# A change to a kernel

A Trainium2 kernel in Tile for eight cores. Each change is traced through the code before it is run; then its result is given, and at the end why.

## The inputs

From the reference program:

~~~python
kernel_name = 'mk_sandwich_d1_jaxref_r4_7fc7d1'
_drawn_inputs = setup_float32
def setup_float32(seed: int=0):
    np.random.seed(seed)
    _w = jnp.asarray
    def _L0_attn_setup():
        import jax, jax.numpy as jnp
        import numpy as np
        B, S, D = (2, 512, 256)
        H = 16
        HD = D // H
        SCALE = HD ** (-0.5)
        key = jax.random.key(0)
        ks = jax.random.split(key, 9)
        init = lambda k, shape: jax.random.normal(k, shape, dtype=jnp.float32) * (1.0 / np.sqrt(shape[-1]))
        return {'x': jax.random.normal(ks[0], (B, S, D), dtype=jnp.float32), 'wq': init(ks[1], (D, D)), 'bq': jnp.zeros((D,), jnp.float32), 'wk': init(ks[2], (D, D)), 'bk': jnp.zeros((D,), jnp.float32), 'wv': init(ks[3], (D, D)), 'bv': jnp.zeros((D,), jnp.float32), 'wo': init(ks[4], (D, D)), 'bo': jnp.zeros((D,), jnp.float32)}
    _L0_attn_in = _L0_attn_setup()
    def _L0_ffn_setup():
        import jax, jax.numpy as jnp
        import numpy as np
        TOP_K = 2
        key = jax.random.key(0)
        ks = jax.random.split(key, 6)
        B, S, D, E = (8, 1024, 256, 8)
        s = 1.0 / np.sqrt(D)
        return {'x': jax.random.normal(ks[0], (B, S, D), dtype=jnp.float32), 'Wr': jax.random.normal(ks[1], (D, E), dtype=jnp.float32) * s, 'br': jnp.zeros((E,), dtype=jnp.float32), 'W1': jax.random.normal(ks[2], (E, D, D), dtype=jnp.float32) * s, 'b1': jnp.zeros((E, D), dtype=jnp.float32), 'W2': jax.random.normal(ks[3], (E, D, D), dtype=jnp.float32) * s, 'b2': jnp.zeros((E, D), dtype=jnp.float32)}
    _L0_ffn_in = _L0_ffn_setup()
    _d = {'L0_attn_x': _L0_attn_in['x'], 'L0_attn_wq': _L0_attn_in['wq'], 'L0_attn_bq': _L0_attn_in['bq'], 'L0_attn_wk': _L0_attn_in['wk'], 'L0_attn_bk': _L0_attn_in['bk'], 'L0_attn_wv': _L0_attn_in['wv'], 'L0_attn_bv': _L0_attn_in['bv'], 'L0_attn_wo': _L0_attn_in['wo'], 'L0_attn_bo': _L0_attn_in['bo'], 'L0_ffn_Wr': _L0_ffn_in['Wr'], 'L0_ffn_br': _L0_ffn_in['br'], 'L0_ffn_W1': _L0_ffn_in['W1'], 'L0_ffn_b1': _L0_ffn_in['b1'], 'L0_ffn_W2': _L0_ffn_in['W2'], 'L0_ffn_b2': _L0_ffn_in['b2']}
    _x0 = _d['L0_attn_x']
    _d['L0_attn_x'] = jax.random.normal(jax.random.fold_in(jax.random.key(0), 1), (4, 2048, 256), dtype=_x0.dtype)
    del _x0
    return _d
def setup_float32(seed=0):
    import zlib
    import numpy as np
    out = dict(_drawn_inputs(seed))
    spreads = {'L0_attn_bq': (0.0, 0.1),
     'L0_attn_bk': (0.0, 0.1),
     'L0_attn_bv': (0.0, 0.1),
     'L0_attn_bo': (0.0, 0.1),
     'L0_ffn_br': (0.0, 0.1),
     'L0_ffn_b1': (0.0, 0.1),
     'L0_ffn_b2': (0.0, 0.1)}
    factors = {}
    for name, (base, spread) in spreads.items():
        noise = np.random.default_rng([zlib.crc32(name.encode()), seed]).standard_normal(out[name].shape)
        drawn = base * np.exp(spread * noise) if base else spread * noise
        out[name] = jnp.asarray(drawn.astype(out[name].dtype))
    for name, factor in factors.items():
        out[name] = (out[name] * factor).astype(out[name].dtype)
    return out
def setup_inputs():
    return {k: jnp.asarray(v).astype(jnp.bfloat16) for k, v in setup_float32(0).items()}
~~~

## The kernel

This version passes the check below.

~~~python
import contextlib
from collections import deque
import ml_dtypes
import numpy as np
import concourse.bass as bass
import concourse.tile as tile
from concourse import mybir
from concourse.masks import make_identity
BF = mybir.dt.bfloat16
F32 = mybir.dt.float32
U32 = mybir.dt.uint32
ACTF = mybir.ActivationFunctionType
ALU = mybir.AluOpType
PSUM = bass.MemoryType.PSUM
ENG = mybir.EngineType
D = 256
H = 16
NU = 8
EPS = 1e-5
SBANKS = 3
SEGMENTS = [[0], [1, 2, 3, 4], [5, 6, 7]]
PHASES = [[0, 1, 2, 3, 4, 5], [6], [7]]
SENDS = [[0, 1, 2, 3, 4, 5], [6, 7]]
BIG = 3.0e38
def input_shard_spec():
    return {"L0_attn_x": (("core_a", "core_b"), None, None)}
def score_tiles():
    tiles, rot = [], 0
    for seg in SEGMENTS:
        streams = []
        for r in range(4):
            pieces = []
            for u in seg:
                for g in range(4):
                    pieces.append((u, 2 * u, 4 * g + r, 128, 0))
                for g in range(4):
                    pieces.append((u, 2 * u + 1, 4 * g + r, 64, 64))
                for j in range(2 * u):
                    for g in range(4):
                        pieces.append((u, j, 4 * g + r, 128, 0))
            banks, cur, used = [], [], 0
            for pc in pieces:
                if used + pc[3] > 512:
                    banks.append(cur)
                    cur, used = [], 0
                cur.append((used, pc))
                used += pc[3]
            banks.append(cur)
            streams.append(banks)
        order = []
        for i in range(max(len(s) for s in streams)):
            for r in range(4):
                if i < len(streams[r]):
                    order.append((r, streams[r][i]))
        tiles += [order[i : i + SBANKS] for i in range(0, len(order), SBANKS)]
    return tiles
def kernel(tc, ins, outs):
    nc = tc.nc
    out = outs[0]
    xs = ins["L0_attn_x"][0]
    with contextlib.ExitStack() as st:
        const = st.enter_context(tc.tile_pool(name="const", bufs=1))
        work = st.enter_context(tc.tile_pool(name="work", bufs=3))
        ppool = st.enter_context(tc.tile_pool(name="ppool", bufs=6))
        ps_s = st.enter_context(tc.tile_pool(name="ps_s", bufs=2, space=PSUM))
        ps_o = st.enter_context(tc.tile_pool(name="ps_o", bufs=1, space=PSUM))
        ps_m = st.enter_context(tc.tile_pool(name="ps_m", bufs=1, space=PSUM))
        st.enter_context(tc.manual_schedule(engines={ENG.PE, ENG.Activation, ENG.DVE, ENG.Pool}))
        xw = [const.tile([128, 2, D], BF, name=f"xw{i}") for i in range(8)]
        def load_x(i):
            src = xs[256 * i : 256 * i + 256, :]
            nc.sync.dma_start(out=xw[i][:], in_=src.rearrange("(j q) d -> q j d", q=128))
        wraw = {nm: const.tile([128, 2, D], BF, name=nm) for nm in ("wq", "wk", "wv", "wo")}
        def load_w(eng, nm):
            eng.dma_start(out=wraw[nm][:], in_=ins[f"L0_attn_{nm}"].rearrange("(k p) n -> p k n", p=128))
        braw = const.tile([1, 2, D], BF, name="braw")
        bv_bc = const.tile([128, D], BF, name="bv_bc")
        bo_bc = const.tile([128, D], BF, name="bo_bc")
        xown = const.tile([128, NU, D], BF, name="xown")
        x0row = const.tile([1, D], BF, name="x0row")
        wr_b = const.tile([128, 2, 8], BF, name="wr_b")
        br_b = const.tile([1, 8], BF, name="br_b")
        maskc = const.tile([128, 64], BF, name="maskc")
        load_w(nc.scalar, "wk")
        load_x(0)
        load_w(nc.sync, "wq")
        nc.gpsimd.dma_start(out=braw[:, 0, :], in_=ins["L0_attn_bq"][None, :])
        nc.gpsimd.dma_start(out=braw[:, 1, :], in_=ins["L0_attn_bk"][None, :])
        load_x(1)
        load_w(nc.sync, "wv")
        nc.sync.dma_start(out=bv_bc[:], in_=ins["L0_attn_bv"][None, :].to_broadcast([128, D]))
        k_ = np.arange(128)[:, None]
        q_ = np.arange(64)[None, :]
        mtab = np.stack([np.where(k_ <= q_, BIG, 0.0), np.where(k_ - 64 <= q_, BIG, 0.0)])
        mtab = nc.inline_tensor(mtab.astype(ml_dtypes.bfloat16), name="mtab")
        p_pe = nc.tensor.partition_id() % 2
        p_sp = nc.sync.partition_id() % 2
        nc.sync.dma_start(out=maskc[:], in_=mtab[bass.ds(p_sp, 1), :, :].rearrange("a p o -> p (a o)"))
        for i in range(2, 8):
            load_x(i)
        for v in range(2):
            src = xs.rearrange("(u s) d -> s u d", s=256)[bass.ds(p_sp * 64 + 128 * v, 64), :, :]
            nc.sync.dma_start(out=xown[64 * v : 64 * v + 64, :, :], in_=src)
        load_w(nc.sync, "wo")
        nc.sync.dma_start(out=bo_bc[:], in_=ins["L0_attn_bo"][None, :].to_broadcast([128, D]))
        nc.sync.dma_start(out=x0row[:], in_=xs[0:1, :])
        nc.sync.dma_start(out=wr_b[:], in_=ins["L0_ffn_Wr"].rearrange("(k p) n -> p k n", p=128))
        nc.sync.dma_start(out=br_b[:], in_=ins["L0_ffn_br"][None, :])
        one1 = const.tile([1, 1], F32, name="one1")
        nc.vector.memset(one1[:], 1.0)
        actw = const.tile([1, 1], F32, name="actw")
        nc.scalar.activation(actw[:], one1[:], ACTF.Exp)
        zer = const.tile([128, 512], BF, name="zer")
        nc.vector.memset(zer[:], 0.0)
        wpad = {nm: const.tile([128, 2, 4, 4, 32], BF, name=nm + "p") for nm in ("wk", "wq")}
        nc.vector.memset(wpad["wk"][:], 0.0)
        nc.vector.memset(wpad["wq"][:], 0.0)
        brow = const.tile([1, 2, 4, 4, 32], BF, name="brow")
        nc.gpsimd.memset(brow[:], 0.0)
        nc.gpsimd.memset(brow[:, 1, :, :, 16:17], 1.0)
        mhalf = const.tile([128, 8], F32, name="mhalf")
        nc.gpsimd.memset(mhalf[:], -0.5)
        one1b = const.tile([1, 1], BF, name="one1b")
        nc.gpsimd.memset(one1b[:], 1.0)
        ident = const.tile([128, 128], BF, name="ident")
        make_identity(nc, ident[:])
        idle = ps_s.tile([128, SBANKS, 512], F32, name="s_ps", tag="s")
        def dummy(n):
            for i in range(n):
                nc.tensor.matmul(idle[:, 0, :], lhsT=zer[:, 0:128], rhs=zer[:], start=True, stop=True)
        dummy(9)
        for i, nm in ((1, "wk"), (0, "wq")):
            for kd in range(2):
                nc.scalar.copy(
                    wpad[nm][:, kd, :, :, 0:16],
                    wraw[nm][:, kd, :].rearrange("p (g h e) -> p g h e", g=4, h=4),
                )
            nc.scalar.copy(
                brow[:, i, :, :, 0:16], braw[:, i, :].rearrange("o (g h e) -> o g h e", g=4, h=4)
            )
        bqk = const.tile([128, 2, 4], F32, name="bqk")
        def bias_cols():
            bps = ps_m.tile([128, 8], F32, name="bps", tag="m")
            for i in range(2):
                for g in range(4):
                    nc.tensor.matmul(
                        bps[:, i * 4 + g : i * 4 + g + 1],
                        lhsT=brow[:, i, g, :, :].rearrange("o h e -> o (h e)"),
                        rhs=one1b[:],
                        start=True,
                        stop=True,
                    )
            nc.vector.tensor_copy(bqk[:].rearrange("p a g -> p (a g)"), bps[:])
        def rstd_of(mv, n, eps=EPS):
            P = mv.shape[0]
            ve = work.tile([P, n], F32, name="ve", tag=f"ve{P}_{n}")
            rs = work.tile([P, n], F32, name="rs", tag=f"rs{P}_{n}")
            nc.gpsimd.tensor_scalar(ve[:], mv[:, :, 1], eps, None, ALU.add)
            nc.gpsimd.tensor_tensor(rs[:], ve[:], mhalf[0:P, 0:n], ALU.pow)
            return rs
        def stats(src_list):
            P = src_list[0].shape[0]
            n = len(src_list)
            mv = work.tile([P, n, 2], F32, name="mv", tag=f"mv{P}_{n}")
            for i, s in enumerate(src_list):
                bs = work.tile([P, 6], F32, name="bs", tag=f"bs{P}")
                nc.vector.bn_stats(bs[:], s)
                nc.vector.bn_aggr(mv[:, i, :], bs[:])
            return mv
        startup = [True, 0]
        def misc(shape, dt, name):
            startup[1] ^= 1
            if startup[0] and startup[1]:
                return ps_o.tile(shape, dt, name=name, tag="o")
            return ps_m.tile(shape, dt, name=name, tag="m")
        KT = [const.tile([128, 4, 256], BF, name=f"KT{i}") for i in range(8)]
        QT = [const.tile([128, 4, 128], BF, name=f"QT{i}") for i in range(8)]
        VA = [const.tile([128, 2, H, 32], BF, name=f"VA{i}") for i in range(8)]
        def project(i):
            mv = stats([xw[i][:, 0, :], xw[i][:, 1, :]])
            rs = rstd_of(mv, 2)
            yield 2, 0
            xn = work.tile([128, 2, D], BF, name="xn")
            for t in range(2):
                nc.vector.tensor_scalar(
                    xn[:, t, :], xw[i][:, t, :], mv[:, t, 0:1], rs[:, t : t + 1], ALU.subtract, ALU.mult
                )
            nc.gpsimd.memset(VA[i][:, :, :, 16:32], 1.0)
            yield 1, 1.0
            tp = misc([128, 2, 256], BF, "tp")
            for kd in range(2):
                for t in range(2):
                    nc.tensor.transpose(
                        tp[:, kd, t * 128 : t * 128 + 128], xn[:, t, kd * 128 : kd * 128 + 128], ident[:]
                    )
            xT = work.tile([128, 2, 256], BF, name="xT")
            nc.vector.tensor_copy(xT[:], tp[:])
            own = xT[:].rearrange("p k (t v q) -> p k t v q", t=2, v=2)
            yield 1, 1.1
            def k_mm(kp, g):
                for kd in range(2):
                    nc.tensor.matmul(
                        kp,
                        lhsT=wpad["wk"][:, kd, g, :, :].rearrange("p h e -> p (h e)"),
                        rhs=xT[:, kd, :],
                        start=kd == 0,
                        stop=kd == 1,
                    )
            def q_mm(qp):
                for g in range(4):
                    for kd in range(2):
                        nc.tensor.matmul(
                            qp[:, g, :].rearrange("p (t q) -> p t q", t=2),
                            lhsT=wpad["wq"][:, kd, g, :, :].rearrange("p h e -> p (h e)"),
                            rhs=own[:, kd, :, bass.ds(p_pe, 1), :].rearrange("p t a q -> p t (a q)"),
                            start=kd == 0,
                            stop=kd == 1,
                        )
            def k_evac(kp, g0, ng):
                nc.vector.tensor_tensor(
                    KT[i][:, g0 : g0 + ng, :],
                    kp,
                    bqk[:, 1, g0 : g0 + ng].unsqueeze(2).to_broadcast([128, ng, 256]),
                    ALU.add,
                )
            def q_evac(qp):
                nc.vector.tensor_tensor(
                    QT[i][:], qp, bqk[:, 0, :].unsqueeze(2).to_broadcast([128, 4, 128]), ALU.add
                )
            if i == 0:
                s = ps_s.tile([128, SBANKS, 512], F32, name="s_ps", tag="s")
                kp = s[:, 1:3, :].rearrange("p a (b t) -> p (a b) t", b=2)
                for g in (2, 3, 0, 1):
                    k_mm(kp[:, g, :], g)
                qp = s[:, 0, :].rearrange("p (g q) -> p g q", g=4)
                q_mm(qp)
                k_evac(kp[:, 2:4, :], 2, 2)
                for g in range(2):
                    nc.scalar.activation(
                        KT[i][:, g, :], kp[:, g, :], ACTF.Identity, bias=bqk[:, 1, g : g + 1]
                    )
                q_evac(qp)
            else:
                qp = misc([128, 4, 128], F32, "qp")
                q_mm(qp[:])
                q_evac(qp[:])
                for gp in range(2):
                    yield 1, 1.2
                    kp = misc([128, 2, 256], F32, "kp")
                    for g2 in range(2):
                        k_mm(kp[:, g2, :], gp * 2 + g2)
                    k_evac(kp[:], gp * 2, 2)
            yield 1, 1.2
            vp = misc([128, 2, 256], F32, "vp")
            for t in range(2):
                for kd in range(2):
                    nc.tensor.matmul(
                        vp[:, t, :],
                        lhsT=xT[:, kd, t * 128 : t * 128 + 128],
                        rhs=wraw["wv"][:, kd, :],
                        start=kd == 0,
                        stop=kd == 1,
                    )
            nc.vector.tensor_tensor(
                VA[i][:, :, :, 0:16],
                vp[:].rearrange("p t (h e) -> p t h e", h=H),
                bv_bc[:].rearrange("p (h e) -> p h e", h=H).unsqueeze(1).to_broadcast([128, 2, H, 16]),
                ALU.add,
            )
        W1 = [const.tile([128, 2, D], BF, name=f"W1_{k}") for k in range(2)]
        W2 = [const.tile([128, 2, D], BF, name=f"W2_{k}") for k in range(2)]
        b1c = const.tile([128, 2, 2], BF, name="b1c")
        b1f = const.tile([128, 2, 2], F32, name="b1f")
        b2r = const.tile([128, 2, D], BF, name="b2r")
        b2s = const.tile([128, D], F32, name="b2s")
        def cols_of(row):
            ps = ps_m.tile([128, 2], F32, name="colp", tag="m")
            for k in range(2):
                nc.tensor.matmul(
                    ps[:, k : k + 1], lhsT=row[:, k * 128 : k * 128 + 128], rhs=one1[:], start=True, stop=True
                )
            c = work.tile([128, 2], F32, name="colc")
            nc.vector.tensor_copy(c[:], ps[:])
            return c
        def row_times(cols, w, n):
            ps = ps_m.tile([1, n], F32, name="rowp", tag="m")
            for k in range(2):
                nc.tensor.matmul(ps[:], lhsT=cols[:, k : k + 1], rhs=w[:, k, :], start=k == 0, stop=k == 1)
            return ps
        def route():
            wv32 = const.tile([128, 2, D], F32, name="wv32")
            wo32 = const.tile([128, 2, D], F32, name="wo32")
            wr32 = const.tile([128, 2, 8], F32, name="wr32")
            nc.gpsimd.tensor_copy(wv32[:], wraw["wv"][:])
            nc.gpsimd.tensor_copy(wo32[:], wraw["wo"][:])
            nc.gpsimd.tensor_copy(wr32[:], wr_b[:])
            mv = stats([x0row[:]])
            rs = rstd_of(mv, 1)
            yield 2, 0
            xn0 = work.tile([1, D], F32, name="lnrow")
            nc.vector.tensor_scalar(xn0[:], x0row[:], mv[:, 0, 0:1], rs[:, 0:1], ALU.subtract, ALU.mult)
            yield 3, 0.7
            c = cols_of(xn0)
            yield 2, 0.7
            v0 = work.tile([1, D], F32, name="v0")
            nc.vector.tensor_tensor(v0[:], row_times(c, wv32, D)[:], bv_bc[0:1, :], ALU.add)
            yield 2, 0.7
            c = cols_of(v0)
            yield 2, 0.7
            y0 = work.tile([1, D], F32, name="y0")
            nc.vector.tensor_tensor(y0[:], row_times(c, wo32, D)[:], bo_bc[0:1, :], ALU.add)
            yield 1, 0
            mv = stats([y0[:]])
            rs = rstd_of(mv, 1)
            yield 2, 0
            l0 = work.tile([1, D], F32, name="lnrow")
            nc.vector.tensor_scalar(l0[:], y0[:], mv[:, 0, 0:1], rs[:, 0:1], ALU.subtract, ALU.mult)
            x1 = work.tile([1, D], F32, name="x10")
            nc.vector.tensor_tensor(x1[:], l0[:], x0row[:], ALU.add)
            mv = stats([x1[:]])
            rs = rstd_of(mv, 1)
            yield 2, 0
            l1 = work.tile([1, D], F32, name="lnrow")
            nc.vector.tensor_scalar(l1[:], x1[:], mv[:, 0, 0:1], rs[:, 0:1], ALU.subtract, ALU.mult)
            yield 3, 0.7
            c = cols_of(l1)
            yield 2, 0.7
            sc = work.tile([1, 8], F32, name="sc")
            nc.vector.tensor_tensor(sc[:], row_times(c, wr32, 8)[:], br_b[:], ALU.add)
            mx = work.tile([1, 8], F32, name="mx")
            ix = const.tile([1, 8], U32, name="ix")
            nc.vector.max_with_indices(mx[:], ix[:], sc[:])
            for k in range(2):
                e = nc.values_load(ix[0:1, k : k + 1], engines=[ENG.SP], min_val=0, max_val=7)
                nc.sync.dma_start(
                    out=W1[k][:],
                    in_=ins["L0_ffn_W1"][bass.ds(e, 1), :, :].rearrange("a (k p) n -> p (a k) n", p=128),
                )
                nc.sync.dma_start(
                    out=W2[k][:],
                    in_=ins["L0_ffn_W2"][bass.ds(e, 1), :, :].rearrange("a (k p) n -> p (a k) n", p=128),
                )
                nc.sync.dma_start(
                    out=b1c[:, k, :],
                    in_=ins["L0_ffn_b1"][bass.ds(e, 1), :].rearrange("a (k p) -> p (a k)", p=128),
                    allow_slow_non_contiguous=True,
                )
                nc.sync.dma_start(
                    out=b2r[:, k, :], in_=ins["L0_ffn_b2"][bass.ds(e, 1), :].to_broadcast([128, D])
                )
            yield 5, 0
            nc.gpsimd.tensor_copy(b1f[:], b1c[:])
            nc.gpsimd.tensor_tensor(b2s[:], b2r[:, 0, :], b2r[:, 1, :], ALU.add)
        tiles = score_tiles()
        nt = len(tiles)
        onat = [const.tile([128, D], BF, name=f"onat{u}") for u in range(NU)]
        npieces = [sum(1 for tl in tiles for _, b in tl for _, pc in b if pc[0] == u) for u in range(NU)]
        need_pair = [max(pc[0] for _, b in tl for _, pc in b) for tl in tiles]
        def emit_qk(t):
            ps = ps_s.tile([128, SBANKS, 512], F32, name="s_ps", tag="s")
            n = max(len(b) for _, b in tiles[t])
            for s in range(n):
                for bi, (r, bank) in enumerate(tiles[t]):
                    if s < len(bank):
                        off, (u, j, h, w, q0) = bank[s]
                        g = h // 4
                        nc.tensor.matmul(
                            ps[:, bi, off : off + w],
                            lhsT=KT[j // 2][32 * r : 32 * r + 32, g, (j % 2) * 128 : (j % 2) * 128 + 128],
                            rhs=QT[u][32 * r : 32 * r + 32, g, q0 : q0 + w],
                            start=True,
                            stop=True,
                        )
            return ps
        def emit_exp(t, ps):
            pt = ppool.tile([128, SBANKS, 512], BF, name="pt")
            fills = [sum(pc[3] for _, pc in bank) for _, bank in tiles[t]]
            if all(f == fills[0] for f in fills):
                nb, f = len(fills), fills[0]
                nc.scalar.activation(pt[:, 0:nb, 0:f], ps[:, 0:nb, 0:f], ACTF.Exp, scale=0.25)
            else:
                for bi, f in enumerate(fills):
                    nc.scalar.activation(pt[:, bi, 0:f], ps[:, bi, 0:f], ACTF.Exp, scale=0.25)
            return pt
        def emit_mask(t, pt):
            runs = []
            for bi, (r, bank) in enumerate(tiles[t]):
                mine_, i = [], 0
                while i < len(bank):
                    off, (u, j, h, w, q0) = bank[i]
                    n = 1
                    while i + n < len(bank) and bank[i + n][1][3] == w and bank[i + n][1][1] == j:
                        n += 1
                    if j >= 2 * u:
                        mine_.append((off, n, w))
                    i += n
                runs.append(mine_)
            if all(x == runs[0] for x in runs):
                todo = [(0, len(runs), x) for x in runs[0]]
            else:
                todo = [(bi, 1, x) for bi, xs_ in enumerate(runs) for x in xs_]
            for bi, nb, (off, n, w) in todo:
                v = pt[:, bi : bi + nb, off : off + n * w].rearrange("p b (n w) -> p b n w", w=w)[:, :, :, 0:64]
                m = maskc[:].unsqueeze(1).unsqueeze(1).to_broadcast([128, nb, n, 64])
                nc.vector.tensor_tensor(v, v, m, ALU.min)
        oacc = {}
        done = [0] * NU
        avq = deque()
        def emit_av(upto):
            while avq and avq[0][0] <= upto:
                cur = min(e[4][0] for e in avq)
                todo = [e for e in avq if e[0] <= upto and e[4][0] == cur]
                for e in todo:
                    avq.remove(e)
                    t, pt, bi, off, (u, j, h, w, q0) = e
                    if u not in oacc:
                        oacc[u] = ps_o.tile([128, H, 32], F32, name="oacc", tag="o")
                    nc.tensor.matmul(
                        oacc[u][q0 : q0 + w, h, :],
                        lhsT=pt[:, bi, off : off + w],
                        rhs=VA[j // 2][:, j % 2, h, :],
                        start=done[u] == 0,
                        stop=done[u] == npieces[u] - 1,
                        skip_group_check=True,
                    )
                    done[u] += 1
                if done[cur] < npieces[cur]:
                    return None
                return cur
            return None
        def normalise(u):
            rc = work.tile([128, H], F32, name="rc")
            nc.vector.reciprocal(rc[:], oacc[u][:, :, 16])
            nc.vector.tensor_tensor(
                onat[u][:].rearrange("p (h e) -> p h e", h=H),
                oacc[u][:, :, 0:16],
                rc[:].unsqueeze(2).to_broadcast([128, H, 16]),
                ALU.mult,
            )
        x1 = [const.tile([128, D], F32, name=f"x1_{u}") for u in range(NU)]
        phase_of = {u: (i, ph.index(u)) for i, ph in enumerate(PHASES) for u in ph}
        hin = [const.tile([128, 2, 128 * len(ph)], BF, name=f"hin{i}") for i, ph in enumerate(PHASES)]
        def transpose2(src, dst):
            tp = ps_m.tile([128, 2, 128], BF, name="tp2", tag="m")
            for k in range(2):
                nc.tensor.transpose(tp[:, k, :], src[:, k * 128 : k * 128 + 128], ident[:])
            nc.vector.tensor_copy(dst, tp[:])
        def post_attn(u):
            oT = work.tile([128, 2, 128], BF, name="oT")
            transpose2(onat[u], oT[:])
            yield 1, 0.9
            ap = ps_m.tile([128, D], F32, name="ap", tag="m")
            for k in range(2):
                nc.tensor.matmul(ap[:], lhsT=oT[:, k, :], rhs=wraw["wo"][:, k, :], start=k == 0, stop=k == 1)
            z = work.tile([128, D], F32, name="z")
            nc.vector.tensor_tensor(z[:], ap[:], bo_bc[:], ALU.add)
            mv = stats([z[:]])
            rs = rstd_of(mv, 1)
            yield 1, 0
            zn = work.tile([128, D], F32, name="zn")
            nc.vector.tensor_scalar(zn[:], z[:], mv[:, 0, 0:1], rs[:, 0:1], ALU.subtract, ALU.mult)
            nc.vector.tensor_tensor(x1[u][:], zn[:], xown[:, u, :], ALU.add)
            mv2 = stats([x1[u][:]])
            rs2 = rstd_of(mv2, 1)
            yield 1, 0
            xn1 = work.tile([128, D], BF, name="xn1")
            nc.vector.tensor_scalar(xn1[:], x1[u][:], mv2[:, 0, 0:1], rs2[:, 0:1], ALU.subtract, ALU.mult)
            yield 2, 0.8
            i, ui = phase_of[u]
            transpose2(xn1, hin[i][:, :, ui * 128 : ui * 128 + 128])
        every = [const.tile([128, 8, len(ph), D], BF, name=f"ev{i}") for i, ph in enumerate(SENDS)]
        mine = [const.tile([128, len(ph), D], BF, name=f"mine{i}") for i, ph in enumerate(SENDS)]
        send_of = {u: (i, ph.index(u)) for i, ph in enumerate(SENDS) for u in ph}
        hT = [const.tile([128, 4, 128 * len(ph)], BF, name=f"hT{i}") for i, ph in enumerate(PHASES)]
        def ffn_up(i):
            nc.scalar.activation(actw[:], one1[:], ACTF.Gelu)
            n = 128 * len(PHASES[i])
            per = min(4, (SBANKS * 512) // n)
            for m0 in range(0, 4, per):
                s = ps_s.tile([128, SBANKS, 512], F32, name="s_ps", tag="s")
                flat = s[:].rearrange("p a b -> p (a b)")
                for km in range(m0, m0 + per):
                    k, m = km // 2, km % 2
                    c = 0
                    while c < n:
                        pos = (km - m0) * n + c
                        w = min(n - c, 512 - pos % 512)
                        for kd in range(2):
                            nc.tensor.matmul(
                                flat[:, pos : pos + w],
                                lhsT=W1[k][:, kd, m * 128 : m * 128 + 128],
                                rhs=hin[i][:, kd, c : c + w],
                                start=kd == 0,
                                stop=kd == 1,
                            )
                        c += w
                for km in range(m0, m0 + per):
                    k, m = km // 2, km % 2
                    pos = (km - m0) * n
                    nc.scalar.activation(
                        hT[i][:, km, :], flat[:, pos : pos + n], ACTF.Gelu, bias=b1f[:, k, m : m + 1]
                    )
        def ffn_down(i):
            last = i == len(PHASES) - 1
            def apply(z, mv, rs, u):
                si, ui = send_of[u]
                zn = work.tile([128, D], F32, name="zn")
                nc.vector.tensor_scalar(zn[:], z[:], mv[:, 0, 0:1], rs[:, 0:1], ALU.subtract, ALU.mult)
                (nc.vector if last else nc.gpsimd).tensor_tensor(mine[si][:, ui, :], zn[:], x1[u][:], ALU.add)
            prev = None
            for ui, u in enumerate(PHASES[i]):
                fp = ps_m.tile([128, D], F32, name="fp", tag="m")
                for km in range(4):
                    nc.tensor.matmul(
                        fp[:],
                        lhsT=hT[i][:, km, ui * 128 : ui * 128 + 128],
                        rhs=W2[km // 2][:, km % 2, :],
                        start=km == 0,
                        stop=km == 3,
                    )
                z = work.tile([128, D], F32, name="z")
                nc.vector.tensor_tensor(z[:], fp[:], b2s[:], ALU.add)
                if prev:
                    apply(*prev)
                mv = stats([z[:]])
                prev = (z, mv, rstd_of(mv, 1, eps=4 * EPS), u)
                yield 1, (1.0 if ui + 1 < len(PHASES[i]) else 0)
            apply(*prev)
        outv = out.rearrange("b (u v p i) d -> p v i b u d", u=8, v=2, p=2)
        def gather(i):
            ph = SENDS[i]
            u0, nu = ph[0], len(ph)
            with tc.collective(
                replica_groups=[list(range(8))], shared_outs=[every[i][:]], sems=1
            ) as cc:
                (recv,) = cc.sems
                inc = cc.remote_dma_broadcast_einops(
                    every[i][:].rearrange("p r u d -> p r (u d)"),
                    mine[i][:].rearrange("p u d -> p (u d)"),
                    remote_sem=recv,
                    repeat="R p f -> S p R f",
                )
                cc.wait_inc(recv, inc, acquire=[every[i][:]])
            src = every[i][:].rearrange("p (b a) u d -> a p b u d", a=2)
            for v in range(2):
                for a in range(2):
                    o, f = outv[a, v, :, :, u0 : u0 + nu, :], src[a, 64 * v : 64 * v + 64]
                    if nu <= 4:
                        for k in range(nu):
                            (nc.scalar if a else nc.sync).dma_start(out=o[:, :, k, :], in_=f[:, :, k, :])
                    else:
                        for b in range(4):
                            nc.sync.dma_start(out=o[:, b], in_=f[:, b])
        p0, p1 = project(0), project(1)
        next(p0)
        next(p0)
        dummy(1)
        next(p0)
        bias_cols()
        next(p1)
        dummy(2)
        next(p0)
        next(p1)
        next(p1)
        scores, pts = {}, {}
        def issue_exp(t):
            pts[t] = emit_exp(t, scores.pop(t))
            for bi, (r, bank) in enumerate(tiles[t]):
                for off, pc in bank:
                    avq.append((t, pts[t], bi, off, pc))
        scores[0] = emit_qk(0)
        issue_exp(0)
        for _ in p0:
            pass
        LAG = 3
        misc_free = [0.0]
        class Side:
            def __init__(self, task, at, cost, prio, kind):
                self.task, self.at, self.cost, self.prio, self.kind = task, at, cost, prio, kind
                self.steps = 0
            def step(self, t):
                self.steps += 1
                if self.cost:
                    misc_free[0] = max(misc_free[0], t) + self.cost
                try:
                    gap, self.cost = next(self.task)
                    self.at = t + gap
                    return True
                except StopIteration:
                    return False
        side = [Side(project(i), 0 if i == 2 else 1, 0, 0.1 * i, ("pair", i)) for i in range(2, 8)]
        side.insert(0, Side(p1, 0, 1.1, 0, ("pair", 1)))
        side[0].steps = 3
        side.append(Side(route(), 20, 0, 3, ("route",)))
        phase_done = {i: 0 for i in range(len(PHASES))}
        up_next = 0
        sends_done = {i: 0 for i in range(len(SENDS))}
        def finished(e, t):
            side.remove(e)
            if e.kind[0] == "post":
                phase_done[phase_of[e.kind[1]][0]] += 1
            elif e.kind[0] == "down":
                for u in PHASES[e.kind[1]]:
                    si = send_of[u][0]
                    sends_done[si] += 1
                    if sends_done[si] == len(SENDS[si]):
                        gather(si)
        def force(pair, steps, t):
            for e in list(side):
                if e.kind[0] == "pair" and e.kind[1] <= pair:
                    while e.steps < steps:
                        if not e.step(t):
                            finished(e, t)
                            break
        t, ended = 0, None
        while t < nt or avq or side or ended is not None:
            if 1 <= t <= nt:
                emit_mask(t - 1, pts[t - 1])
            if t + 1 < nt:
                force(need_pair[t + 1], 6, t)
                scores[t + 1] = emit_qk(t + 1)
            if t == LAG:
                startup[0] = False
            if 0 <= t - LAG < nt:
                force(need_pair[t - LAG], 99, t)
            if ended is not None:
                normalise(ended)
                side.append(Side(post_attn(ended), max(t + 1, 38), 0.8, 2 if ended < 7 else 1, ("post", ended)))
            ended = emit_av(t - LAG if t < nt else nt)
            if ended is not None and t >= nt:
                normalise(ended)
                side.append(Side(post_attn(ended), t, 0.8, 1, ("post", ended)))
                ended = None
            active = [e for e in side if e.kind[0] == "pair"][:2] + [e for e in side if e.kind[0] != "pair"]
            ran_misc = False
            for e in sorted(active, key=lambda e: (e.cost == 0, e.prio)):
                if e.at > t:
                    continue
                if e.cost and (ran_misc or misc_free[0] > t + 0.3):
                    continue
                ran_misc = ran_misc or e.cost > 0
                if not e.step(t):
                    finished(e, t)
            if t + 1 < nt:
                issue_exp(t + 1)
            if up_next < len(PHASES) and phase_done[up_next] == len(PHASES[up_next]):
                if not any(e.kind[0] == "route" for e in side) and (up_next == 0 or t >= nt + 1):
                    ffn_up(up_next)
                    side.append(Side(ffn_down(up_next), t + 1, 1.0, 1, ("down", up_next)))
                    up_next += 1
            t += 1
~~~

## The check

Each version is built for the chip and then run in the instruction-level simulator with its race detector on. The run must end, and the outputs must be finite and agree with the reference within bounds. A version can fail by a data race, a semaphore race, a deadlock, NaN or inf, wrong values, a read of memory that it has not written, or a refusal by the build. The simulator fills memory that was never written with NaN and refuses most reads of bytes that still belong to an earlier tile. Tile gives a tile its slot at its first write; tiles of one tag take their slots in the order in which the code first writes them, while other ready work may be reordered; a deadlock over slots is found when the kernel is built. The race detector takes semaphore waits and drains, with what follows from them, as order. Queue order serves between TensorE's matmuls and transposes, except in the row-tile case below; on another engine it does not order a compute instruction's write after an earlier compute instruction's read, whatever the distance. It also counts as data races, when nothing orders them, two engines on one PSUM bank and 32-partition quadrant, reads included; two matmuls from different row tiles of one tiling mode into one bank and quadrant; and two Pool instructions in which different Q7 cores both read or both write the same 16 partitions, the cores being counted from each operand's start partition. A wait on an engine's compute instruction covers its earlier compute instructions. Most reads of SBUF or PSUM bytes last written under another tensor's name are refused, padding included.

## Change 1, to the kernel above

~~~diff
--- before.py
+++ after.py
@@ -140,7 +140,7 @@
             )
         bqk = const.tile([128, 2, 4], F32, name="bqk")
         def bias_cols():
-            bps = ps_m.tile([128, 8], F32, name="bps", tag="m")
+            bps = ps_o.tile([128, 8], F32, name="bps", tag="o")
             for i in range(2):
                 for g in range(4):
                     nc.tensor.matmul(
@@ -170,10 +170,10 @@
         startup = [True, 0]
         def misc(shape, dt, name):
             startup[1] ^= 1
-            if startup[0] and startup[1]:
+            if startup[0] and not startup[1]:
                 return ps_o.tile(shape, dt, name=name, tag="o")
             return ps_m.tile(shape, dt, name=name, tag="m")
-        KT = [const.tile([128, 4, 256], BF, name=f"KT{i}") for i in range(8)]
+        KT = [[const.tile([128, 2, 256], BF, name=f"KT{i}_{a}") for a in range(2)] for i in range(8)]
         QT = [const.tile([128, 4, 128], BF, name=f"QT{i}") for i in range(8)]
         VA = [const.tile([128, 2, H, 32], BF, name=f"VA{i}") for i in range(8)]
         def project(i):
@@ -187,14 +187,20 @@
                 )
             nc.gpsimd.memset(VA[i][:, :, :, 16:32], 1.0)
             yield 1, 1.0
-            tp = misc([128, 2, 256], BF, "tp")
+            if i == 0:
+                tp = ps_s.tile([128, 2, 256], BF, name="tp0", tag="s")
+            else:
+                tp = misc([128, 2, 256], BF, "tp")
             for kd in range(2):
                 for t in range(2):
                     nc.tensor.transpose(
                         tp[:, kd, t * 128 : t * 128 + 128], xn[:, t, kd * 128 : kd * 128 + 128], ident[:]
                     )
             xT = work.tile([128, 2, 256], BF, name="xT")
-            nc.vector.tensor_copy(xT[:], tp[:])
+            if i == 1:
+                nc.scalar.copy(xT[:], tp[:])
+            else:
+                nc.vector.tensor_copy(xT[:], tp[:])
             own = xT[:].rearrange("p k (t v q) -> p k t v q", t=2, v=2)
             yield 1, 1.1
             def k_mm(kp, g):
@@ -216,11 +222,11 @@
                             start=kd == 0,
                             stop=kd == 1,
                         )
-            def k_evac(kp, g0, ng):
+            def k_evac(kp, gp):
                 nc.vector.tensor_tensor(
-                    KT[i][:, g0 : g0 + ng, :],
+                    KT[i][gp][:],
                     kp,
-                    bqk[:, 1, g0 : g0 + ng].unsqueeze(2).to_broadcast([128, ng, 256]),
+                    bqk[:, 1, 2 * gp : 2 * gp + 2].unsqueeze(2).to_broadcast([128, 2, 256]),
                     ALU.add,
                 )
             def q_evac(qp):
@@ -228,18 +234,23 @@
                     QT[i][:], qp, bqk[:, 0, :].unsqueeze(2).to_broadcast([128, 4, 128]), ALU.add
                 )
             if i == 0:
-                s = ps_s.tile([128, SBANKS, 512], F32, name="s_ps", tag="s")
-                kp = s[:, 1:3, :].rearrange("p a (b t) -> p (a b) t", b=2)
-                for g in (2, 3, 0, 1):
-                    k_mm(kp[:, g, :], g)
-                qp = s[:, 0, :].rearrange("p (g q) -> p g q", g=4)
+                s1 = ps_s.tile([128, SBANKS, 512], F32, name="s_ps", tag="s")
+                kp = s1[:, 0, :].rearrange("p (b t) -> p b t", b=2)
+                k_mm(kp[:, 0, :], 2)
+                k_mm(kp[:, 1, :], 3)
+                k_evac(kp, 1)
+                qp = ps_o.tile([128, 4, 128], F32, name="qp", tag="o")
                 q_mm(qp)
-                k_evac(kp[:, 2:4, :], 2, 2)
+                q_evac(qp)
+                s2 = ps_s.tile([128, SBANKS, 512], F32, name="s_ps", tag="s")
                 for g in range(2):
+                    k_mm(s2[:, 0, 256 * g : 256 * g + 256], g)
                     nc.scalar.activation(
-                        KT[i][:, g, :], kp[:, g, :], ACTF.Identity, bias=bqk[:, 1, g : g + 1]
-                    )
-                q_evac(qp)
+                        KT[i][0][:, g, :],
+                        s2[:, 0, 256 * g : 256 * g + 256],
+                        ACTF.Identity,
+                        bias=bqk[:, 1, g : g + 1],
+                    )
             else:
                 qp = misc([128, 4, 128], F32, "qp")
                 q_mm(qp[:])
@@ -249,7 +260,7 @@
                     kp = misc([128, 2, 256], F32, "kp")
                     for g2 in range(2):
                         k_mm(kp[:, g2, :], gp * 2 + g2)
-                    k_evac(kp[:], gp * 2, 2)
+                    k_evac(kp[:], gp)
             yield 1, 1.2
             vp = misc([128, 2, 256], F32, "vp")
             for t in range(2):
@@ -366,7 +377,7 @@
                         g = h // 4
                         nc.tensor.matmul(
                             ps[:, bi, off : off + w],
-                            lhsT=KT[j // 2][32 * r : 32 * r + 32, g, (j % 2) * 128 : (j % 2) * 128 + 128],
+                            lhsT=KT[j // 2][g // 2][32 * r : 32 * r + 32, g % 2, (j % 2) * 128 : (j % 2) * 128 + 128],
                             rhs=QT[u][32 * r : 32 * r + 32, g, q0 : q0 + w],
                             start=True,
                             stop=True,
@@ -410,6 +421,7 @@
             while avq and avq[0][0] <= upto:
                 cur = min(e[4][0] for e in avq)
                 todo = [e for e in avq if e[0] <= upto and e[4][0] == cur]
+                todo.sort(key=lambda e: -e[4][3])
                 for e in todo:
                     avq.remove(e)
                     t, pt, bi, off, (u, j, h, w, q0) = e
@@ -553,14 +565,14 @@
                             nc.sync.dma_start(out=o[:, b], in_=f[:, b])
         p0, p1 = project(0), project(1)
         next(p0)
+        next(p1)
         next(p0)
-        dummy(1)
-        next(p0)
-        bias_cols()
         next(p1)
         dummy(2)
         next(p0)
         next(p1)
+        bias_cols()
+        next(p0)
         next(p1)
         scores, pts = {}, {}
         def issue_exp(t):
@@ -570,8 +582,8 @@
                     avq.append((t, pts[t], bi, off, pc))
         scores[0] = emit_qk(0)
         issue_exp(0)
-        for _ in p0:
-            pass
+        next(p1)
+        next(p1)
         LAG = 3
         misc_free = [0.0]
         class Side:
@@ -589,8 +601,9 @@
                 except StopIteration:
                     return False
         side = [Side(project(i), 0 if i == 2 else 1, 0, 0.1 * i, ("pair", i)) for i in range(2, 8)]
-        side.insert(0, Side(p1, 0, 1.1, 0, ("pair", 1)))
-        side[0].steps = 3
+        side.insert(0, Side(p0, 0, 1.2, 0, ("pair", 0)))
+        side.insert(1, Side(p1, 0, 1.2, 0, ("pair", 1)))
+        side[0].steps = side[1].steps = 6
         side.append(Side(route(), 20, 0, 3, ("route",)))
         phase_done = {i: 0 for i in range(len(PHASES))}
         up_next = 0
@@ -612,6 +625,7 @@
                         if not e.step(t):
                             finished(e, t)
                             break
+                    misc_free[0] = min(misc_free[0], t + 1)
         t, ended = 0, None
         while t < nt or avq or side or ended is not None:
             if 1 <= t <= nt:
@@ -631,14 +645,14 @@
                 normalise(ended)
                 side.append(Side(post_attn(ended), t, 0.8, 1, ("post", ended)))
                 ended = None
-            active = [e for e in side if e.kind[0] == "pair"][:2] + [e for e in side if e.kind[0] != "pair"]
-            ran_misc = False
+            active = [e for e in side if e.kind[0] == "pair"][: 4 if t < LAG else 2] + [e for e in side if e.kind[0] != "pair"]
+            ran_misc = 0
             for e in sorted(active, key=lambda e: (e.cost == 0, e.prio)):
                 if e.at > t:
                     continue
-                if e.cost and (ran_misc or misc_free[0] > t + 0.3):
+                if e.cost and (ran_misc >= 2 if t < LAG else ran_misc or misc_free[0] > t + 0.3):
                     continue
-                ran_misc = ran_misc or e.cost > 0
+                ran_misc += e.cost > 0
                 if not e.step(t):
                     finished(e, t)
             if t + 1 < nt:
~~~

### Trace

1. The hunks in order.
- `bias_cols`: `bps` moves from `ps_m` tag "m" to `ps_o` tag "o", one bank each.
- `misc`: the toggle's sense is inverted, so the first call takes "m".
- `KT[i]` becomes two tiles `[128, 2, 256]` for g 0-1 and 2-3.
- `tp` of pair 0 goes to `ps_s` tag "s" as `tp0`. The `xT` copy of pair 1 moves to ScalarE.
- `k_evac` takes `gp`; pair 0 uses `s1`, `qp` (tag "o") and `s2`.
- `emit_qk` indexes `KT[j // 2][g // 2]` with `g % 2`.
- `emit_av` sorts `todo` by width, widest first.
- The startup order of `next(p0)`, `next(p1)`, `dummy`, `bias_cols` is changed.
- `p0` joins `side`; p0 and p1 both get `steps = 6`.
- `force` caps `misc_free`.
- `active` takes four pairs instead of two while `t < LAG`; two misc steps per trip are allowed there.

2. Tag "s", two slots of three banks. First writes in code order: `idle` (slot 0, `dummy(9)` and `dummy(2)`), `tp0` (slot 1), `s1`, `s2`, then the tile of `emit_qk(0)`. Does any tile have a use after the tile that needs its slot? The last `idle` write is in `dummy(2)`, before `s1`. `tp0` is last read by the DVE copy in the same step, before `s2`. `s1` is last read by `k_evac(kp, 1)`, before `emit_qk(0)`. Each release lies earlier in program order, so the chain moves.

3. Tags "o" and "m", one bank each. First `misc` call is p1's `tp`: the toggle becomes 1, hence "m". `bps` takes "o" and is read by `tensor_copy(bqk...)`. Pair 0's `qp` takes "o" next and is read by `q_evac(qp)` in the same step. Then p1's `qp` (toggle 0) takes "o", its `kp` tiles "m" and "o". Each is written and evacuated within one step. `startup[0] = False` at t = 3 precedes the first `oacc` write in `emit_av(0)`, so no `misc` tile later asks for "o".

4. Pair 0's new K path. `k_mm(kp[:, 0, :], 2)` finishes its kd group before group 3 begins, so the second `start` clears bits only of a finished group. In the loop over `s2`, ScalarE reads columns of bank 0 and then TensorE writes group 1 into that bank. PSUM is guarded by bank and quadrant as the Trainium skill's PSUM page requires, and Tile orders same-bank accesses of two engines within a tensor. The bias `bqk[:, 1, g : g + 1]` is written by `bias_cols()`, called before this `next(p0)`.

5. Operand form. `q_evac(qp)` is handed the tile and not `qp[:]`, while the other branch writes `q_evac(qp[:])`. Does the instruction accept a tile in place of an access pattern? No printed line decides it, and the Trainium skill does not say. It stays a small risk of a refusal.

6. `KT` indexing: h = 4g + r, g from 0 to 3. For g = 3 the read is `KT[..][1][.., 1, ..]`, written by `k_evac(kp, 1)` from group 3. For g = 0 it is `KT[0][0][:, 0, :]`, written by ScalarE. `k_evac` takes the bias at `2 * gp : 2 * gp + 2`. The indices agree.

7. AV order. `done[u] == 0` sets `start` on the first matmul of a unit. With the old order that is a 128-wide piece (`q0 = 0`) for each unit; the sort puts width 128 first within one `todo`, keeping it a four-quadrant clear. Removal from `avq` is by element, and the loop head `avq[0][0] <= upto` still ends. Addition order changes only rounding.

8. Step counts. By the loop, p0 has had four `next` calls and waits before `vp`. p1 has had four before `emit_qk(0)` and two after: statistics, `xn`, `tp`, `qp`, two `kp`; it waits before `vp`. `steps = 6` serves `force(…, 6, t)` for both.

9. Now the side loop with four active pairs, against the `work` pool: `bufs=3`, so each tag has three slots. A pair's first step writes `mv` (tag `mv128_2`) and `rs` (tag `rs128_2`). They are last read in the second step, by `nc.vector.tensor_scalar(xn[:, t, :], ..., mv[:, t, 0:1], rs[:, t : t + 1], ...)`. How many are live at once?

10. Trip t = 0. `SEGMENTS[0]` gives eight banks, hence tiles 0, 1, 2, all with u = 0, so `force(need_pair[1], 6, 0)` does nothing: p0 already has 6. `active` holds pairs 0, 1, 2, 3. Pair 0 has cost 1.2 and at 0: it runs `vp` and ends. Pair 1: `ran_misc` is 1, under 2, so it runs `vp` and ends. Pair 2 has at 0: it runs its first step and yields `2, 0`, so its `at` is 2 and its cost 0. Pair 3 has at 1 and is skipped.

11. Trip t = 1. `need_pair[2]` is 0, so nothing is forced. `side` now lists pairs 2 to 7, and `[: 4 if t < LAG else 2]` gives 2, 3, 4, 5. Pair 2 is skipped because `e.at > t` (2 > 1). Pairs 3, 4 and 5 have `at` 1 and cost 0, so the misc gate does not stop them: each runs `stats` and `rstd_of`.

12. Slots of `mv128_2` in order of first write: pair 0 slot 0, pair 1 slot 1, pair 2 slot 2, pair 3 slot 0, pair 4 slot 1. Slots 0 and 1 are free, because the `xn` of pairs 0 and 1 was issued at startup. Pair 5 is the fourth live one and needs pair 2's slot. Pair 2's `mv` is released only after its `tensor_scalar`, which the code issues at t = 2, after pair 5's `bn_aggr`.

13. Can DVE run pair 2's `tensor_scalar` ahead? Both are `nc.vector` instructions, and `tc.manual_schedule(engines={..., ENG.DVE, ...})` puts DVE under the written order. So pair 5's `bn_aggr` waits for a slot whose release lies behind it on the same queue. `rs128_2` has the same fourth live tile, Pool's `pow` for pair 5 waiting on that DVE read. With the previous limit of two pairs, at most two such tiles were live.

14. Remaining places. `xT` also has three slots, but only pair 2 could reach its `tp` by t = 3, and pairs 0 and 1 are finished; it adds no earlier cycle. The cap on `misc_free` alters only timing decisions.

15. Weighing. The wait of step 12 occurs on every schedule that keeps DVE in written order, and a slot deadlock is met when the kernel is built. The unsliced `qp` of step 5 would be met earlier still if refused, but nothing printed shows that it is. The forecast is that the build finds a deadlock over the slots of `mv128_2`, caused by four pairs in flight on three buffers.

Verdict before the run: it deadlocks (chance of passing: 5 in 100).

### Result

The version deadlocked.

~~~text
concourse.bass_interp.DeadlockException: Deadlock detected!
Tile mv_453 (needed by I-456, InstBNStatsAggregate from kernel.py::168) is waiting for a slot of tag 'mv128_2' of pool 'work' (bufs=3); all of that tag's slots are held by mv_406, mv_431, mv_442.
If the tiles on a line above must be live at the same time, raise bufs= for their tag or give some of them another tag.
Core 0, ins I-458, InstBNStats from kernel.py::167 deadlocked waiting for instruction I-456, InstBNStatsAggregate from kernel.py::168 to start in instruction I-458
Core 0, ins I-459, InstBNStatsAggregate from kernel.py::168 deadlocked waiting for instruction I-458, InstBNStats from kernel.py::167 to complete in instruction I-459
Core 0, ins I-462, InstTensorScalarPtr from kernel.py::158 deadlocked waiting for instruction I-456, InstBNStatsAggregate from kernel.py::168 to complete in instruction I-462
Core 0, ins I-462, InstTensorScalarPtr from kernel.py::158 deadlocked waiting for instruction I-459, InstBNStatsAggregate from kernel.py::168 to complete in instruction I-462
Core 0, ins I-463, InstTensorTensor from kernel.py::159 deadlocked waiting for instruction I-462, InstTensorScalarPtr from kernel.py::158 to complete in instruction I-463
Core 0, ins I-466, InstTensorTensor from kernel.py::416 deadlocked waiting for instruction I-459, InstBNStatsAggregate from kernel.py::168 to start in instruction I-466
Core 0, ins I-467, InstTensorTensor from kernel.py::416 deadlocked waiting for instruction I-466, InstTensorTensor from kernel.py::416 to start in instruction I-467
Core 0, ins I-468, InstTensorTensor from kernel.py::416 deadlocked waiting for instruction I-467, InstTensorTensor from kernel.py::416 to start in instruction I-468
Core 0, ins I-483, InstTensorScalarPtr from kernel.py::185 deadlocked waiting for instruction I-468, InstTensorTensor from kernel.py::416 to start in instruction I-483
Core 0, ins I-484, InstTensorScalarPtr from kernels/ti
~~~

## Trying a fix

Steps 9 to 13 found this fault. `mv_453` is pair 5's statistics tile; `mv_406`, `mv_431` and `mv_442` are those of pairs 2, 3 and 4, filling `bufs=3`. A repair needs a fourth slot for `mv128_2` and `rs128_2`, keeping the four active pairs.

~~~diff
--- before.py
+++ after.py
@@ -62,4 +62,5 @@
         const = st.enter_context(tc.tile_pool(name="const", bufs=1))
         work = st.enter_context(tc.tile_pool(name="work", bufs=3))
+        held = st.enter_context(tc.tile_pool(name="held", bufs=4))
         ppool = st.enter_context(tc.tile_pool(name="ppool", bufs=6))
         ps_s = st.enter_context(tc.tile_pool(name="ps_s", bufs=2, space=PSUM))
@@ -155,5 +156,5 @@
             P = mv.shape[0]
             ve = work.tile([P, n], F32, name="ve", tag=f"ve{P}_{n}")
-            rs = work.tile([P, n], F32, name="rs", tag=f"rs{P}_{n}")
+            rs = held.tile([P, n], F32, name="rs", tag=f"rs{P}_{n}")
             nc.gpsimd.tensor_scalar(ve[:], mv[:, :, 1], eps, None, ALU.add)
             nc.gpsimd.tensor_tensor(rs[:], ve[:], mhalf[0:P, 0:n], ALU.pow)
@@ -162,5 +163,5 @@
             P = src_list[0].shape[0]
             n = len(src_list)
-            mv = work.tile([P, n, 2], F32, name="mv", tag=f"mv{P}_{n}")
+            mv = held.tile([P, n, 2], F32, name="mv", tag=f"mv{P}_{n}")
             for i, s in enumerate(src_list):
                 bs = work.tile([P, 6], F32, name="bs", tag=f"bs{P}")
~~~

Four slots hold the statistics of pairs 2 to 5; pair 6 enters the active list only after `LAG`, when two pairs are active and pairs 2 to 4 have finished. `xn` and `xT` need no fourth slot, since pairs 3 to 5 have only run their first step before t = 3. The pool adds a few small tiles of SBUF. What remains is a fault in the new startup order or PSUM sharing that the deadlock hid; none appears in the code. Chance of passing: 88 in 100.

The patched version passed the check.

The run confirms that the patched version builds and that the check passes; it was not run on a chip. The patch cures the fault and adds no order, and the four active pairs stay. It gives up one more slot of SBUF for each `mv` and `rs` tag. The sentence before the run that a repair needs a fourth slot for `rs128_2` too is too strong: no run moved `mv` alone, and by the code that shortage would not have deadlocked. The code shows no other place to mend.

## Why change 1 failed

An instruction that waits for a slot can never start if all of that tag's slots are held and each is released only by an instruction behind it on the same engine, when the engine is held to written order. The deadlock message and `tc.manual_schedule`, which lists `ENG.DVE`, give this rule. Before the change, `[:2]` protected the three buffers of `stats`: only two pairs could stand between their first and second steps.

The shortage of `rs128_2` alone would only have made Pool wait, because pair 5's `pow` is on Pool's queue, and neither the DVE read that frees pair 2's `rs` nor any DVE instruction ahead of that read waits for it.

On a chip. The build stops while the instructions are being ordered, so no program exists and nothing reaches a chip.

The trace in hindsight. Steps 10 to 13 decided the case and hold.

Step 5's doubt about `q_evac(qp)` is settled: the patched version leaves that line unchanged and passes. Step 13's second shortage, `rs128_2`, is not shown by the message; the patched version gives that tag a fourth slot as well. Step 13 rested on `tc.manual_schedule` keeping DVE in written order, which the chain of waits in the message bears out.

To carry over. When a change lets more generator tasks run at once, count for each pool tag the tiles written before a yield and read after it, across all tasks that may be in flight, and compare the count with `bufs`, most of all on an engine held to written order.
